# A change to a kernel

A Trainium2 kernel in raw Bass. Each change is traced through the code before it is run; then its result is given, and at the end why.

## The inputs

From the reference program:

~~~python
kernel_name = 'mk_decoder_postln_d2_seqx_r8_1e1409'
~~~

The reference program's inputs, by name, type and shape:

~~~text
x: float32 [32, 64, 256]
ctx_2048: float32 [32, 64, 256]
L0_attn_wq: float32 [2048, 256]
L0_attn_wk: float32 [512, 256]
L0_attn_wv: float32 [512, 256]
L0_attn_wo: float32 [256, 2048]
L0_xattn_w_in: float32 [192, 64]
L0_xattn_b_in: float32 [192]
L0_xattn_w_out: float32 [64, 64]
L0_xattn_b_out: float32 [64]
L0_xattn_w_ct: float32 [64, 64]
L0_xattn_b_ct: float32 [64]
L0_ffn_gate_w: float32 [256, 8]
L0_ffn_up_w: float32 [256, 1024]
L0_ffn_down_w: float32 [1024, 256]
L0_ffn_expert_weight: float32 [256, 256]
L0_ffn_ln_gamma: float32 [256]
L0_ffn_ln_beta: float32 [256]
L1_attn_w_qkv: float32 [256, 8192]
L1_attn_w_z: float32 [256, 4096]
L1_attn_w_b: float32 [256, 32]
L1_attn_w_a: float32 [256, 32]
L1_attn_conv_w: float32 [8192, 4]
L1_attn_dt_bias: float32 [32]
L1_attn_a_log: float32 [32]
L1_attn_norm_w: float32 [128]
L1_attn_w_out: float32 [4096, 256]
L1_xattn_gamma: float32 []
L1_ffn_gate_w: float32 [64, 256]
L1_ffn_w_gate: float32 [64, 96, 256]
L1_ffn_w_up: float32 [64, 96, 256]
L1_ffn_w_down: float32 [64, 256, 96]
~~~

## The kernel

This version passes the check below. Parts that the changes do not touch are left out, as marked.

~~~python
import itertools
from contextlib import ExitStack
import concourse.bass as bass
import numpy as np
from concourse import mybir
F32 = mybir.dt.float32
BF16 = mybir.dt.bfloat16
ALU = mybir.AluOpType
ACT = mybir.ActivationFunctionType
AX = mybir.AxisListType
P = 128
D = 256
# ... lines 13 to 15 left out
ROWS = SEQ * NSEQ
TILES = ROWS // P
LN_EPS = 1e-5
class Mem:
    closed = []
    def __init__(self, nc, ctx, stage):
        self.nc, self.ctx, self.stage, self.used = nc, ctx, stage, []
        ctx.callback(self.close)
    def close(self):
# ... lines 25 to 39 left out
class NormSems:
    def __init__(self, m, u):
        self.r, self.st, self.mv, self.var, self.rstd, self.out = (
# ... lines 43 to 52 left out
def norm_rstd(pool, s, mv, var, eps, power, rstd, turn, n):
# ... lines 54 to 56 left out
    for j in range(n):
        pool.wait_ge(s.var, turn * n + j + 1)
        pool.tensor_tensor(rstd[j], var[j], power, ALU.pow).then_inc(s.rstd, 1)
def norm_apply(dve, s, out, r, mv, rstd, turn, n, done=None):
    for j in range(n):
        dve.wait_ge(s.rstd, turn * n + j + 1)
        dve.tensor_scalar(out[j], r[j], mv[j][:, 0:1], rstd[j], ALU.subtract, ALU.mult)\
           .then_inc(done or s.out, 1)
def stage_lightning(nc, src, dst, A):
    H, HKV, DH = 16, 4, P
# ... lines 67 to 79 left out
    with ExitStack() as ctx:
# ... lines 81 to 86 left out
        ident = m.sb("ident", [P, P])
        power, eps = (m.sb(name, [P, 1]) for name in ("power", "eps"))
        U = range(SLOTS)
# ... lines 90 to 103 left out
        rstd = [m.sb(f"rstd{u}", [P, TS]) for u in U]
        bank = [[m.ps(f"bank{u}{k}") for k in range(4)] for u in U]
        BLOCK = 4
        ident_in, turn_in, wv_in, decay_in, wo_in = (m.sem(f"{name}_in") for name in ("ident", "turn", "wv", "decay", "wo"))
# ... lines 108 to 134 left out
        with nc.Block() as block:
            @block.sync
            def _(sp):
# ... lines 138 to 143 left out
                sp.dma_start(ident[:, :], A["ident"]).then_inc(ident_in, 16)
# ... lines 145 to 170 left out
            def _(pe):
                pe.wait_ge(ident_in, 16)
                for turn in range(TURNS):
                    for k, u in steps:
# ... lines 175 to 179 left out
                        if k == 0:
                            pe.wait_ge(x_in[u], turn * 16 + 16)
                            for c in range(DC):
                                for t in range(TS):
                                    last = pe.transpose(b[:, c * N + t * P:c * N + t * P + P],
                                                        x[u][:, t, c * P:c * P + P], ident[:, :])
# ... lines 186 to 253 left out
            def _(dve):
                dve.wait_ge(turn_in, 32)
                half = P // 2
                for turn in range(TURNS):
                    for k, u in steps:
# ... lines 259 to 275 left out
                        elif k == Y0:
# ... lines 277 to 284 left out
                            norm_apply(dve, ln[u], [y[u][:, t, :] for t in range(TS)], rs, mvs,
                                       [rstd[u][:, t:t + 1] for t in range(TS)], turn, TS)
            @block.gpsimd
            def _(pool):
# ... lines 289 to 291 left out
                for turn in range(TURNS):
                    for k, u in steps:
# ... lines 294 to 297 left out
                        elif k == Y0:
                            norm_rstd(pool, ln[u], [mv[u][:, t, :] for t in range(TS)],
                                      [var[u][:, t:t + 1] for t in range(TS)], eps[:, :], power[:, :],
                                      [rstd[u][:, t:t + 1] for t in range(TS)], turn, TS)
class Rows:
    K, E, CAP = 8, 64, 512
    BASE, RANKS = D, D + 4
    WIDTH = RANKS + E // 4
    TOP = 2 * E * CAP
    def __init__(self, m):
        self.row = m.sb("row", [P, TILES, self.WIDTH])
        self.weight = m.sb("weight", [P, TILES, self.E])
# ... lines 310 to 316 left out
def stage_banded(nc, src, ctxt, xc, ident, qd, kd, A, early_weights):
    H, DH, T, PARTS = 16, 8, D, 3
    QB, KB = T // P, T // P
# ... lines 320 to 322 left out
    SLOTS, RING, GROUP, LAG, FIRSTS, BEHIND = 4, 12, 4, 32, 4, 6
    UNITS = TILES * H
    SCALE = float(np.float32(1.0) / np.sqrt(np.float32(DH)))
    plan = {"prepare": -36, "split0": -35, "split1": -33, "split2": -31, "split3": -29, "split4": -27, "spread": -28, "gather": -17, "values": -2, "fetch": -8, "tops": 17, "turn": 21,
            "place": 22, "unload": 53, "sort": 55, "invert": 56, "ratio": 58, "wo": 63, "ct": 66, "close": 67, "store": 70}
    def timeline():
        for g in range(plan["prepare"], UNITS + plan["store"] - H + 1):
# ... lines 330 to 337 left out
            for what, offset in plan.items():
                if (g - offset) % H == 0 and 0 <= (g - offset) // H < TILES:
                    yield what, (g - offset) // H
    def since(n):
        return max(n, 0)
    with ExitStack() as ctx:
# ... lines 344 to 348 left out
        early, loads = [], [(ident[:, :], "ident"), (perm[:, :, :].rearrange("p a c -> p (a c)"), "perm")]
# ... lines 350 to 363 left out
        K = [m.sb(f"K{u}", [FULL, H, T], BF16) for u in range(SLOTS)]
# ... lines 365 to 370 left out
        oraw = [m.sb(f"oraw{u}", [P, 2, T]) for u in range(2)]
# ... lines 372 to 374 left out
        var, rstd = [m.sb(f"var{u}", [P, 1]) for u in range(2)], [m.sb(f"rstd{u}", [P, 1]) for u in range(2)]
        near = [m.ps(f"near{k_}", (P, 1024)) for k_ in range(2)]
        score = [m.ps(f"score{k_}") for k_ in range(2)]
        out, misc = m.ps("out"), m.ps("misc")
        early_in, weights_in, consts, bits_ready = m.sem("early_in"), m.sem("weights_in"), m.sem("consts_ready"), m.sem("bits_ready")
        x_in, first_in = m.sems("x_in", TILES), m.sem("first_in")
# ... lines 381 to 385 left out
        v_filled, v_ready = m.sem("v_filled"), m.sem("v_ready")
# ... lines 387 to 395 left out
        with nc.Block() as block:
            @block.sync
            def _(sp):
# ... lines 399 to 408 left out
                for what, t in timeline():
                    if what == "fetch":
# ... lines 411 to 414 left out
                        if t + 3 < TILES:
# ... lines 416 to 448 left out
            def _(pe):
                pe.wait_ge(early_in, 16 * len(early))
                held = None
                for what, n in timeline():
                    if what == "prepare":
# ... lines 454 to 456 left out
                        pe.matmul(misc[:, 0:T], w["xa_wq"][:, :], x[:, n, :], start=True, stop=True)
                        pe.matmul(misc[:, T:2 * T], w["xa_wk"][:, :], x[:, n, :], start=True, stop=True).then_inc(qk_filled, 1)
                        held = (qk_ready, since(n + 1))
                    elif what == "values":
# ... lines 461 to 465 left out
                        for b in range(KB):
                            cols = slice(b * P, b * P + P)
                            last = pe.matmul(misc[:, cols], x[:, n, cols], w["xa_wv"][:, :], start=True, stop=True)
                        last.then_inc(v_filled, 1)
# ... lines 470 to 487 left out
                    elif what == "turn":
# ... lines 489 to 491 left out
                        for i in range(QB):
                            last = pe.matmul(misc[0:PARTS * H, i * P:i * P + P], toppart[n % 2][:, i, :, :].rearrange("p c j -> p (c j)"),
# ... lines 494 to 525 left out
                    elif what == "sort":
# ... lines 527 to 529 left out
                        for i in range(2):
                            for a in range(2):
                                last = pe.matmul(misc[a * SEQ:a * SEQ + SEQ, (1 - i) * T:(1 - i) * T + T], perm[:, 1 - i, :],
                                                 oraw[n % 2][:, a, :], start=True, stop=True, skip_group_check=True)
                        last.then_inc(sort_filled, 1)
                        held = (o_ready, since(n + 1))
                    elif what == "wo":
# ... lines 537 to 539 left out
                        pe.matmul(misc[:, 0:T], w["xa_wo"][:, :], o[n % 2][:, :], start=True, stop=True).then_inc(wo_filled, 1)
                        held = (z_ready, since(n + 1))
                    elif what == "ct":
# ... lines 543 to 545 left out
                        pe.matmul(misc[:, 0:T], w["xa_wct"][:, :], gated[n % 2][:, :], start=True, stop=True).then_inc(ct_filled, 1)
                        held = (ln[n % 2].r, n // 2 + 1)
            @block.scalar
            def _(act):
# ... lines 550 to 552 left out
                for what, n in timeline():
                    if what == "prepare":
# ... lines 555 to 558 left out
                        act.activation(qk[u][:, 0, :], misc[:, 0:T], ACT.Identity, bias=bq[:, :], scale=SCALE)
                        act.activation(qk[u][:, 1, :], misc[:, T:2 * T], ACT.Identity, bias=bias["xa_bk"][:, :]).then_inc(qk_ready, 1)
                    elif what == "turn":
# ... lines 562 to 564 left out
                        act.copy(topT[n % 2][:, :], misc[0:PARTS * H, 0:T]).then_inc(topT_ready, 1)
# ... lines 566 to 571 left out
                    elif what == "unload":
# ... lines 573 to 575 left out
                        act.copy(oraw[n % 2][:, :, :].rearrange("p a q -> p (a q)"), out[:, :]).then_inc(oraw_ready, 1)
                    elif what == "wo":
# ... lines 578 to 582 left out
                        act.activation(z[n % 2][:, :], misc[:, 0:T], ACT.Relu, bias=bias["xa_bo"][:, :]).then_inc(z_ready, 1)
            @block.vector
            def _(dve):
                dve.wait_ge(weights_in, 16 * len(loads))
                for what, n in timeline():
# ... lines 588 to 597 left out
                    elif what == "values":
                        dve.wait_ge(v_filled, since(n + 1))
# ... lines 600 to 602 left out
                        for b in range(2):
                            dve.tensor_tensor(V[n % SLOTS][:, :, :, :].rearrange("p i (a b g) e -> p b (i a) g e", a=2, b=2)[:, b, :, :, 16 * b:16 * b + DH],
                                              misc[:, 0:T].rearrange("p (k b g d) -> p b k g d", b=2, g=4, d=DH)[:, b, :, :, :],
                                              bv[:, b * 32:b * 32 + 32].rearrange("p (g d) -> p g d", d=DH).unsqueeze(1).broadcast_to([P, 4, 4, DH]),
                                              ALU.add).then_inc(v_ready, 1)
                    elif what == "invert":
                        dve.wait_ge(sort_filled, since(n + 1))
                        dve.reciprocal(rden[u][:, 0:P], misc[:, T:T + P]).then_inc(rden_ready, 1)
                    elif what == "ratio":
                        dve.reciprocal(rden[u][:, P:T], misc[:, T + P:2 * T]).then_inc(rden_ready, 1)
# ... lines 613 to 615 left out
                        dve.tensor_tensor(o[u][:, :], misc[:, 0:T], rden[u][:, :], ALU.mult).then_inc(o_ready, 1)
                    elif what == "close":
                        dve.wait_ge(ct_filled, since(n + 1))
                        dve.scalar_tensor_tensor(out=r[u][:, :], in0=misc[:, 0:T], scalar=bias["xa_bct"][:, :],
                                                 in1=x[:, n, :], op0=ALU.add, op1=ALU.add).then_inc(ln[u].r, 1)
                        norm_stats(dve, ln[u], [r[u][:, :]], [st[u][:, :]], [mv[u][:, :]], waiter[u], n // 2, 1)
                    elif what == "store":
                        norm_apply(dve, ln[u], [x[:, n, :]], [r[u][:, :]], [mv[u][:, :]], [rstd[u][:, :]], n // 2, 1)
            @block.gpsimd
            def _(pool):
# ... lines 626 to 638 left out
                for what, n in timeline():
# ... lines 640 to 648 left out
                    elif what.startswith("split"):
# ... lines 650 to 659 left out
                        else:
                            pool.tensor_tensor(rest[u][:, :, :], left[:, :, :], part[u][:, i, :, :], ALU.subtract).then_inc(split_step, 1)
                        if (n, step) == (0, SPLITS - 1):
                            pool.wait_ge(weights_in, 16 * len(loads))
                            pool.tensor_copy(ident16[:, :], ident[:, :]).then_inc(bits_ready, 1)
                            pool.tensor_copy(band16[:, :], band[:, :]).then_inc(bits_ready, 1)
                        elif (n, step) == (1, SPLITS - 1):
                            prefill()
                    elif what == "tops":
                        pool.wait_ge(top_ready, since(n * H // 2 + H // 2))
                        if since(n - 1) > 0:
                            pool.wait_ge(topT_filled, since(n - 1))
                        left = top[u]
                        for i in range(PARTS):
                            if since(n * SPLITS + 2 * i) > 0:
                                pool.wait_ge(topsplit_step, since(n * SPLITS + 2 * i))
                            pool.tensor_copy(toppart[u][:, :, i, :], left[:, :, :]).then_inc(topsplit_step, 1)
                            if i + 1 < PARTS:
                                pool.wait_ge(topsplit_step, since(n * SPLITS + 2 * i + 1))
                                pool.tensor_tensor(toprest[u][:, :, :], left[:, :, :], toppart[u][:, :, i, :], ALU.subtract).then_inc(topsplit_step, 1)
                                left = toprest[u]
                    elif what == "wo":
                        pool.wait_ge(z_ready, since(n + 1))
                        if since(n - 1) > 0:
                            pool.wait_ge(ct_filled, since(n - 1))
                        pool.tensor_tensor(gated[u][:, :], z[u][:, :], c[:, n, :], ALU.mult).then_inc(gated_ready, 1)
                    elif what == "close":
                        norm_rstd(pool, ln[u], [mv[u][:, :]], [var[u][:, :]], eps[:, :], power[:, :], [rstd[u][:, :]], n // 2, 1)
class Split:
    TILES, PARTS, DH, WIDTH = 2, 3, 8, D
    SHAPE = [P, PARTS, 2, D]
    @classmethod
    def spread(cls, sp, part, qd, kd, u, sem, done, landed):
        for i in range(cls.PARTS):
            sp.wait_ge(sem, done + i + 1)
            for half, scratch, copies in ((0, qd, (i,)), (1, kd, (i, i + cls.PARTS) if i + 1 < cls.PARTS else (i,))):
                for row in copies:
                    sp.dma_start(scratch[u, row * cls.DH:row * cls.DH + cls.DH, :].rearrange("d (j c) -> j d c", c=cls.WIDTH),
                                 part[:, i, half, :]).then_inc(landed, 16)
def stage_cross(nc, xc, qd, kd, rows, xbuf, early_weights, A):
    H, DH, T, PARTS = 16, 8, D, 3
    QB, KB = T // P, T // P
    NEAR, FULL = PARTS * PARTS * DH, PARTS * PARTS * DH + PARTS
    SLOTS, RING, GROUP, LAG, FIRSTS = 4, 8, 4, 32, 8
    UNITS, HELD = TILES * H, Split.TILES
    SCALE = float(np.float32(1.0) / np.sqrt(np.float32(DH)))
    E, CHOSEN = Rows.E, Rows.K
    TOP = Rows.TOP
# ... lines 708 to 717 stand in the diff
                yield "S", g
            if "C" in main and 0 <= g - LAG < UNITS:
                yield "C", g - LAG
            if "V" in main and 0 <= g - LAG - 2 < UNITS and (g - LAG - 2) % GROUP == GROUP - 1:
                yield "V", (g - LAG - 2) // GROUP
            for what, offset in plan.items():
                if (g - offset) % H == 0 and 0 <= (g - offset) // H < TILES + (FLIPPED if what == "mid" else 0):
                    yield what, (g - offset) // H
    def head(n):
        j = n % H
        return j // 8 * 8 + j % 4 * 2 + j // 4 % 2
    def since(n):
        return max(n, 0)
    with ExitStack() as ctx:
        m = Mem(nc, ctx, "cf")
        ident, ident16 = m.sb("ident", [P, P]), m.sb("ident16", [P, P], BF16)
        ones16 = m.sb("ones16", [PARTS * H, T], BF16)
        power, eps, gamma = m.sb("power", [P, 1]), m.sb("eps", [P, 1]), m.sb("gamma", [P, 1])
        gate, triangle, ones = m.sb("gate", [P, DC, E]), m.sb("triangle", [P, P]), m.sb("ones", [P, P])
        queue, dest = m.sb("queue", [P, E]), m.sb("dest", [P, TILES])
        rest = [m.sb(f"rest{u}", [P, 2, T]) for u in PAIR]
        part = [m.sb(f"part{u}", [P, PARTS, 2, T], BF16) for u in PAIR]
        Q = [m.sb(f"Q{u}", [FULL, H, T], BF16) for u in range(SLOTS)]
        K = [m.sb(f"K{u}", [FULL, H, T], BF16) for u in range(SLOTS)]
        V = [m.sb(f"V{u}", [P, KB, H, 32]) for u in range(SLOTS)]
        top, toprest = ([m.sb(f"{n}{u}", [P, QB, H]) for u in PAIR] for n in ("top", "toprest"))
        toppart = [m.sb(f"toppart{u}", [P, QB, PARTS, H], BF16) for u in PAIR]
        topT = [m.sb(f"topT{u}", [PARTS * H, T], BF16) for u in PAIR]
        prob = [m.sb(f"prob{k_}", [P, KB, T]) for k_ in range(RING)]
        oraw, rden = [m.sb(f"oraw{u}", [P, 2, T]) for u in PAIR], [m.sb(f"rden{u}", [P, QB * H]) for u in PAIR]
        oT, r = ([m.sb(f"{n}{u}", [P, T]) for u in PAIR] for n in ("oT", "r"))
        st, mv = [m.sb(f"st{u}", [P, 6]) for u in PAIR], [m.sb(f"mv{u}", [P, 2]) for u in PAIR]
        waiter, var, rstd, shift = ([m.sb(f"{n}{u}", [P, 1]) for u in PAIR] for n in ("waiter", "var", "rstd", "shift"))
        yT = [m.sb(f"yT{u}", [P, DC, P]) for u in PAIR]
        ntop, total, rtotal = ([m.sb(f"{n}{u}", [P, 1]) for u in PAIR] for n in ("ntop", "total", "rtotal"))
        expd, chance, left, mask, before, chosen, spot, address = (
            [m.sb(f"{n}{u}", [P, E]) for u in PAIR] for n in ("expd", "chance", "left", "mask", "before", "chosen", "spot", "address"))
        top8, found = ([m.sb(f"{n}{u}", [P, CHOSEN]) for u in PAIR] for n in ("top8", "found"))
        to = [m.sb(f"to{u}", [P, CHOSEN], mybir.dt.uint32) for u in PAIR]
        near = [m.ps(f"near{k_}", (P, 1024)) for k_ in range(2)]
        score = [m.ps(f"score{k_}") for k_ in range(2)]
        out, misc = m.ps("out"), m.ps("misc")
        weights_in, route_in, consts, bits_ready = m.sem("weights_in"), m.sem("route_in"), m.sem("consts_ready"), m.sem("bits_ready")
        ones_in, ones_ready, v_zeroed, v_ones = m.sem("ones_in"), m.sem("ones_ready"), m.sem("v_zeroed"), m.sem("v_ones")
        first_in = m.sem("first_in")
        spread_in, gather_in, top_in = m.sems("spread_in", 2), m.sems("gather_in", SLOTS), m.sems("top_in", SLOTS)
        cast_ready, sub_ready, topsplit_step = m.sem("cast_ready"), m.sem("sub_ready"), m.sem("topsplit_step")
        v_filled, v_ready = m.sem("v_filled"), m.sem("v_ready")
# ... lines 766 to 781 left out
        with nc.Block() as block:
            @block.sync
            def _(sp):
# ... lines 785 to 798 left out
                for t, name in ((ident, "ident"), (gamma, "gamma")):
                    sp.dma_start(t[:, :], A[name]).then_inc(weights_in, 16)
                for what, t in timeline(SP_PLAN):
# ... lines 802 to 813 left out
                    elif what == "place":
                        s = t % SLOTS
                        if t == TILES - 1:
# ... lines 817 to 819 left out
                for u in PAIR:
                    sp.wait_ge(scattered[u], TILES // 2 * CHOSEN * 16)
            @block.tensor
            def _(pe):
# ... lines 824 to 829 left out
                for what, n in timeline(PE_PLAN, "SCV"):
# ... lines 831 to 848 left out
                            pe.wait_ge(ones_in, SLOTS * 16)
                        if j == 0:
                            pe.wait_ge(top_in[s], t // SLOTS * 16 + 16)
                        if since(n - 1) > 0:
                            pe.wait_ge(prob_ready, since(n - 1))
                        b = score[n % 2]
                        for i in range(KB):
                            last = pe.matmul(b[:, i * T:i * T + T], K[s][:, head(n), i * P:i * P + P], Q[s][:, head(n), :], start=True, stop=True)
                        last.then_inc(score_filled, 1)
                    elif what == "V":
                        t, g = n // GROUP, n % GROUP
                        a = g // 2
                        if g == 0:
                            pe.wait_ge(v_ready, 2 * t + 2)
                            if since(t) > 0:
                                pe.wait_ge(oraw_ready, since(t))
                        pe.wait_ge(prob_ready, since(n * GROUP + GROUP))
                        for i in range(KB):
                            for h in range(GROUP):
                                last = pe.matmul(out[32 * h:32 * h + 32, a * T:a * T + T], V[t % SLOTS][:, i, head(g * GROUP + h), :],
                                                 prob[(n * GROUP + h) % RING][:, i, :], start=g % 2 == 0 and i == 0,
                                                 stop=g % 2 == 1 and i == KB - 1, skip_group_check=True)
                        last.then_inc(out_filled, 1)
                    elif what == "mid":
                        take()
                        if n >= FLIPPED:
                            t = n - FLIPPED
                            pe.wait_ge(ln[t % 2].out, t // 2 + 1)
                            for k in range(DC):
                                last = pe.transpose(misc[:, k * P:k * P + P], rows.row[:, t, k * P:k * P + P], ident[:, :])
                            last.then_inc(yT_filled, 1)
                            held.append((yT_ready, since(t + 1)))
                        if n < TILES:
                            for b in range(KB):
                                last = pe.transpose(misc[:, T + b * P:T + b * P + P], xc[:, n, 1, b * P:b * P + P], ident[:, :])
                            last.then_inc(v_filled, 1)
                            held.append((v_ready, 2 * n + 2))
                    elif what == "turn":
                        if n == 0:
                            pe.wait_ge(bits_ready, 1)
                        pe.wait_ge(topsplit_step, n * SPLITS + SPLITS)
                        take((topT_ready, since(n + 1)))
                        for i in range(QB):
                            last = pe.matmul(misc[0:PARTS * H, i * P:i * P + P], toppart[n % 2][:, i, :, :].rearrange("p c j -> p (c j)"),
                                             ident16[:, :], start=True, stop=True)
                        last.then_inc(topT_filled, 1)
                    elif what == "sort":
                        pe.wait_ge(oraw_ready, since(n + 1))
# ... lines 897 to 904 stand in the diff
                        take((ln[n % 2].r, n // 2 + 1))
                        for i in range(QB):
                            last = pe.transpose(misc[:, i * P:i * P + P], oT[n % 2][:, i * P:i * P + P], ident[:, :])
                        last.then_inc(back_filled, 1)
                    elif what == "logits":
                        if n == 0:
                            pe.wait_ge(route_in, 16 * 4)
                        pe.wait_ge(yT_ready, since(n + 1))
                        take((exp_ready, since(n + 1)))
                        for k in range(DC):
                            last = pe.matmul(misc[:, T:T + E], yT[n % 2][:, k, :], gate[:, k, :], start=k == 0, stop=k == DC - 1)
                        last.then_inc(logits_filled, 1)
                    elif what == "number":
                        if n == 0:
                            pe.wait_ge(seen_blank, 1)
                        pe.wait_ge(mask_ready, since(n + 1))
                        take((spot_ready, since(n + 1)))
                        pe.matmul(misc[:, T + E:T + 2 * E], triangle[:, :], mask[n % 2][:, :], start=True, stop=False)
                        pe.matmul(misc[:, T + E:T + 2 * E], ones[:, :], before[n % 2][:, :], start=False, stop=True).then_inc(pos_filled, 1)
            @block.scalar
            def _(act):
                for what, n in timeline(ACT_PLAN, "C"):
                    u = n % 2
                    if what == "C":
                        act.wait_ge(score_filled, since(n + 1))
                        if since((n - RING) // GROUP + 1) > 0:
                            act.wait_ge(out_filled, since((n - RING) // GROUP + 1))
                        act.activation(prob[n % RING][:, :, :].rearrange("p i k -> p (i k)"), score[n % 2][:, :], ACT.Exp, scale=SCALE)\
                           .then_inc(prob_ready, 1)
                    elif what.startswith("cast"):
                        i = int(what[4:])
                        if n < HELD:
                            continue
                        if i == 0:
                            if n >= HELD + 2:
                                act.wait_ge(spread_in[u], (n - HELD - 2) // 2 * WRITES + WRITES)
                        else:
                            act.wait_ge(sub_ready, (n - HELD) * (PARTS - 1) + i)
                        act.copy(part[u][:, i, :, :], rest[u][:, :, :] if i else xc[:, n, :, :]).then_inc(cast_ready, 1)
                        if n == HELD and i == PARTS - 1:
                            act.wait_ge(ones_ready, 1)
                            for k in range(SLOTS):
                                act.dma_start(K[k][NEAR:FULL, :, :], ones16[:, :]).then_inc(ones_in, 16)
                            act.dma_start(gate[:, :, :], A["moe_gateT"].rearrange("(c p) e -> p c e", p=P)).then_inc(route_in, 16)
                            for table, name in ((triangle, "triangle"), (queue, "queue_base"), (dest, "dest_base")):
                                act.dma_start(table[:, :], A[name]).then_inc(route_in, 16)
                    elif what == "mid":
                        if n >= FLIPPED:
                            t = n - FLIPPED
                            act.wait_ge(yT_filled, since(t + 1))
                            if since(t - 1) > 0:
                                act.wait_ge(logits_filled, since(t - 1))
                            act.copy(yT[t % 2][:, :, :].rearrange("p k r -> p (k r)"), misc[:, 0:T]).then_inc(yT_ready, 1)
                        if n < TILES:
                            act.wait_ge(v_filled, since(n + 1))
                            act.wait_ge(v_ones, SLOTS)
                            if n >= SLOTS:
                                act.wait_ge(out_filled, since((n - SLOTS) * GROUP + GROUP))
                            for b in range(2):
                                act.copy(V[n % SLOTS][:, :, :, :].rearrange("p i (a g b) e -> p b (i a) g e", a=2, b=2)[:, b, :, :, 16 * b:16 * b + DH],
                                         misc[:, T:2 * T].rearrange("p (k g b d) -> p b k g d", g=4, b=2, d=DH)[:, b, :, :, :]).then_inc(v_ready, 1)
                    elif what == "turn":
                        act.wait_ge(topT_filled, since(n + 1))
                        if n >= 2:
                            act.wait_ge(top_in[(n - 2) % SLOTS], (n - 2) // SLOTS * 16 + 16)
                        act.copy(topT[u][:, :], misc[0:PARTS * H, 0:T]).then_inc(topT_ready, 1)
                    elif what == "unload":
                        act.wait_ge(out_filled, since(n * GROUP + GROUP))
                        if since(n - 1) > 0:
                            act.wait_ge(sort_filled, since(n - 1))
                        act.copy(oraw[u][:, :, :].rearrange("p a q -> p (a q)"), out[:, :]).then_inc(oraw_ready, 1)
                    elif what == "apply":
                        act.wait_ge(ln[u].r, n // 2 + 1)
                        act.wait_ge(shift_ready, since(n + 1))
                        act.activation(rows.row[:, n, 0:T], r[u][:, :], ACT.Identity, bias=shift[u][:, :], scale=rstd[u][:, :])\
                           .then_inc(ln[u].out, 1)
                    elif what == "exp":
                        act.wait_ge(ntop_ready, since(n + 1))
                        if since(n - 1) > 0:
                            act.wait_ge(chance_ready, since(n - 1))
                        act.activation(expd[u][:, :], misc[:, T:T + E], ACT.Exp, bias=ntop[u][:, :], accum_out=total[u][:, :])\
                           .then_inc(exp_ready, 1)
            @block.vector
            def _(dve):
                dve.wait_ge(weights_in, 16 * 2)
                for what, n in timeline(DVE_PLAN, "S"):
                    u = n % 2
                    count = [n * STEPS]
                    def chained(ins):
                        ins.then_inc(step, 1)
                        count[0] += 1
                        dve.wait_ge(step, count[0])
                    if what == "S":
                        if u:
                            t, j = n // H, head(n - 1)
                            dve.wait_ge(near_filled, since(n + 1))
                            if since((t - 1) * SPLITS) > 0:
                                dve.wait_ge(topsplit_step, since((t - 1) * SPLITS))
                            dve.tensor_reduce(top[t % 2][:, :, j:j + 3:2].rearrange("p i j -> p j i"),
# ... lines 1004 to 1010 stand in the diff
                        if since(n - 1) > 0:
                            dve.wait_ge(back_filled, since(n - 1))
                        dve.tensor_tensor(oT[u][:, :].rearrange("p (h d) -> p h d", d=DH), by_head[:, :, 0:DH],
                                          rden[u][:, :].unsqueeze(2).broadcast_to([P, QB * H, DH]), ALU.mult).then_inc(oT_ready, 1)
                    elif what == "close":
                        dve.wait_ge(back_filled, since(n + 1))
                        if n >= 2:
                            dve.wait_ge(ln[u].out, n // 2)
                        dve.scalar_tensor_tensor(out=r[u][:, :], in0=misc[:, 0:T], scalar=gamma[:, :], in1=xc[:, n, 0, :],
                                                 op0=ALU.mult, op1=ALU.add).then_inc(ln[u].r, 1)
                        norm_stats(dve, ln[u], [r[u][:, :]], [st[u][:, :]], [mv[u][:, :]], waiter[u], n // 2, 1)
                    elif what == "ntop":
                        dve.wait_ge(logits_filled, since(n + 1))
                        dve.tensor_reduce(ntop[u][:, :], misc[:, T:T + E], AX.X, ALU.max, negate=True).then_inc(ntop_ready, 1)
                    elif what == "choose":
                        dve.wait_ge(exp_ready, since(n + 1))
                        chained(dve.reciprocal(rtotal[u][:, :], total[u][:, :]))
                        dve.tensor_scalar(chance[u][:, :], expd[u][:, :], rtotal[u][:, 0:1], None, ALU.mult).then_inc(chance_ready, 1)
                        dve.wait_ge(chance_ready, since(n + 1))
                        dve.max(top8[u][:, :], chance[u][:, :]).then_inc(step, 1)
                        if n == 0:
                            dve.wait_ge(seen_blank, 1)
                        else:
                            if since(n - 1) > 0:
                                dve.wait_ge(pos_filled, since(n - 1))
                        dve.tensor_tensor(before[u][:, :], before[1 - u][:, :], mask[1 - u][:, :], ALU.add).then_inc(step, 1)
                        count[0] += 2
                        dve.wait_ge(step, count[0])
                        chained(dve.match_replace(left[u][:, :], top8[u][:, :], chance[u][:, :], -1.0))
                        dve.tensor_scalar(mask[u][:, :], left[u][:, :], 0.0, None, ALU.is_lt).then_inc(mask_ready, 1)
                        dve.wait_ge(mask_ready, since(n + 1))
                        if n == 0:
                            dve.wait_ge(rows_blank, 2)
                        dve.tensor_tensor_scan(rows.ranks(rows.row[:, n, :])[:, 4 * Rows.RANKS:4 * Rows.RANKS + E], ones[:, 0:E],
                                               mask[u][:, :], 0.0, ALU.mult, ALU.add).then_inc(step, 1)
                    elif what == "number":
                        count[0] += 5
                        if n == 0:
                            dve.wait_ge(route_in, 16 * 4)
                        pos = misc[:, T + E:T + 2 * E]
                        dve.wait_ge(pos_filled, since(n + 1))
                        dve.scalar_tensor_tensor(out=chosen[u][:, :], in0=pos, scalar=float(Rows.CAP), in1=mask[u][:, :],
                                                 op0=ALU.is_lt, op1=ALU.mult).then_inc(step, 1)
                        dve.tensor_tensor(spot[u][:, :], queue[:, :], pos, ALU.subtract).then_inc(spot_ready, 1)
                        count[0] += 1
                        dve.wait_ge(step, count[0])
                        dve.wait_ge(spot_ready, since(n + 1))
                        chained(dve.tensor_tensor(address[u][:, :], spot[u][:, :], chosen[u][:, :], ALU.mult))
# ... lines 1059 to 1063 left out
                        if n >= 2:
                            dve.wait_ge(scattered[u], n // 2 * CHOSEN * 16)
                        dve.tensor_scalar(to[u][:, :], found[u][:, :], -1.0, float(TOP), ALU.mult, ALU.add).then_inc(to_ready, 1)
            @block.gpsimd
            def _(pool):
# ... lines 1069 to 1074 left out
                def prefill():
# ... lines 1076 to 1084 left out
                    pool.tensor_copy(ident16[:, :], ident[:, :]).then_inc(bits_ready, 1)
                    pool.memset(rows.row[:, :, Rows.BASE + 1:Rows.RANKS], 0.0).then_inc(rows_blank, 1)
                for what, n in timeline(POOL_PLAN):
# ... lines 1088 to 1101 left out
                    elif what == "tops":
# ... lines 1103 to 1118 left out
                    elif what == "rstd":
                        norm_rstd(pool, ln[u], [mv[u][:, :]], [var[u][:, :]], eps[:, :], power[:, :], [rstd[u][:, :]], n // 2, 1)
                        pool.wait_ge(ln[u].rstd, n // 2 + 1)
                        pool.tensor_scalar(shift[u][:, :], mv[u][:, 0:1], rstd[u][:, 0:1], -1.0, ALU.mult, ALU.mult).then_inc(shift_ready, 1)
                    elif what.startswith("send"):
# ... lines 1124 to 1129 left out
def stage_moe(nc, xc, dst, qd, kd, xbuf, ytok, A):
    E, K, CAP = Rows.E, Rows.K, Rows.CAP
    QB = CAP // P
    WIDTH = Rows.WIDTH
    U32 = mybir.dt.uint32
    with ExitStack() as outer:
# ... lines 1136 to 1139 left out
        ident, rank = m.sb("ident", [P, P]), m.sb("rank", [P, K])
        weight = m.sb("share", [P, TILES, K])
# ... lines 1142 to 1150 left out
        def early_weights(sp):
            sp.dma_start(ident[:, :], A["ident"]).then_inc(consts_in, 16)
# ... lines 1153 to 1157 left out
        with ExitStack() as ctx:
            m = Mem(nc, ctx, "exp")
            AHEAD, INPUTS, RESULTS = 4, 3, 3
            cur = [[m.sb(f"cur{a}{s}", [P, QB], U32) for s in S] for a in range(AHEAD)]
            SLOTS, RING, SCALED = 7, 4, 2
# ... lines 1163 to 1174 left out
            waiter, var, rstd, shift = ([m.sb(f"{n}{u}", [P, 1]) for u in range(RING)] for n in ("waiter", "var", "rstd", "shift"))
# ... lines 1176 to 1197 left out
            with nc.Block() as block:
                @block.sync
                def _(sp):
# ... lines 1201 to 1227 left out
                    for t in range(TILES + 2):
                        if t + SLOTS < TILES:
# ... lines 1230 to 1235 left out
                    for u in range(RING):
                        sp.wait_ge(stored[u], len(range(u, TILES, RING)) * 16)
                @block.tensor
                def _(pe):
                    def turn_over(i):
                        for s in S:
# ... lines 1242 to 1244 left out
                            for c in range(DC):
                                for b in range(QB):
                                    last = pe.transpose(pxy[s][c][:, b * P:b * P + P], xg[i % INPUTS][s][:, b, c * P:c * P + P], ident[:, :])
# ... lines 1248 to 1279 left out
                    for t in range(TILES):
# ... lines 1281 to 1292 left out
                def _(act):
# ... lines 1294 to 1319 left out
                    def diagonals(t):
# ... lines 1321 to 1323 left out
                        for k in range(TURNED):
                            last = act.mul(diag[t % RING][:, k, :], ident[:, :], weight[:, t, SCALED + k:SCALED + k + 1])
# ... lines 1326 to 1328 left out
                    for t in range(TILES):
                        u = t % RING
                        if t + RING < TILES:
# ... lines 1332 to 1335 left out
                        act.activation(out[u][:, :], part[u][:, :], ACT.Identity, bias=shift[u][:, :], scale=rstd[u][:, :])\
                           .then_inc(ln[u].out, 1)
                @block.vector
                def _(dve):
# ... lines 1340 to 1378 left out
                    dve.wait_ge(weight_ready, TILES)
                    for first in range(0, TILES, 2):
# ... lines 1381 to 1402 left out
                def _(pool):
# ... lines 1404 to 1418 left out
                    for t in range(TILES):
# ... lines 1420 to 1422 left out
                        norm_rstd(pool, ln[u], [mv[u][:, :]], [var[u][:, :]], eps[:, :], power[:, :], [rstd[u][:, :]], t // RING, 1)
                        pool.wait_ge(ln[u].rstd, t // RING + 1)
                        pool.tensor_scalar(shift[u][:, :], mv[u][:, 0:1], rstd[u][:, 0:1], -1.0, ALU.mult, ALU.mult).then_inc(shift_ready, 1)
# ... lines 1426 to 1434 left out
class DeltaState:
    def __init__(self, m):
        self.ident, self.ones = m.sb("ident", [P, P]), m.sb("ones", [P, P])
# ... lines 1438 to 1440 left out
        self.beta, self.gsum = m.sb("beta", [P, TILES, 32]), m.sb("gsum", [P, TILES, 32])
def stage_delta(nc, xc, state, weights, weights_held, scan, xbuf, ytok, qd, kd, A):
    NK, NV, DH, KS = 16, 32, P, 4
# ... lines 1444 to 1447 left out
    S = N // SEQ
# ... lines 1449 to 1452 left out
    with ExitStack() as outer:
        m = Mem(nc, outer, "gd")
        ident, ones, xT, beta, gsum = state.ident, state.ones, state.xT, state.beta, state.gsum
# ... lines 1456 to 1458 left out
        with ExitStack() as ctx:
            m = Mem(nc, ctx, "mlp")
            I, E, RING = 1024, 8, 4
            IC, PAIR, HALF = I // P, range(2), TS // 2
# ... lines 1463 to 1474 left out
            var, rstd, waiter = ([[m.sb(f"{n}{j}{t}", [P, 1]) for t in range(TS)] for j in PAIR] for n in ("var", "rstd", "waiter"))
# ... lines 1476 to 1518 left out
            number = {event: k for k, event in enumerate(fills)}
            def place(event):
                return bank[number[event] % RING]
            def emptied(event):
                k = number[event] - RING
# ... lines 1524 to 1528 left out
            def full(event):
                return number[event] + 1
            Mem.clear(nc)
            with nc.Block() as block:
# ... lines 1533 to 1544 left out
                def _(pe):
                    for event in order():
# ... lines 1547 to 1553 left out
                        if what == "turn":
                            for t in range(TS):
                                last = pe.transpose(b[:, t * P:t * P + P], x[s][:, t, i * P:i * P + P], ident[:, :])
# ... lines 1557 to 1573 left out
                        elif what == "flip":
# ... lines 1575 to 1577 left out
                            for c in range(DC):
                                for t in range(HALF):
                                    last = pe.transpose(pt[i][:, (c * HALF + t) * P:(c * HALF + t) * P + P],
                                                        xc[:, s * TS + i * HALF + t, 0, c * P:c * P + P], ident[:, :])
# ... lines 1582 to 1647 left out
                def _(dve):
# ... lines 1649 to 1653 left out
                    for event in order():
# ... lines 1655 to 1666 left out
                        elif what == "down":
# ... lines 1668 to 1677 left out
                            dve.wait_ge(ln[0].rstd, turn + 1)
                            dve.scalar_tensor_tensor(out=r1[i][:, :], in0=centred[i][:, :], scalar=rstd[0][i][:, :], in1=xb[u][:, i, :],
                                                     op0=ALU.mult, op1=ALU.add).then_inc(ln[1].r, 1)
                            norm_stats(dve, ln[1], [r1[i][:, :]], [st[1][i][:, :]], [mv[1][i][:, :]], waiter[1][i], turn, 1)
                            norm_apply(dve, ln[1], [xc[:, turn, 0, :]], [r1[i][:, :]], [mv[1][i][:, :]], [rstd[1][i][:, :]], turn, 1)
# ... lines 1683 to 1711 left out
                def _(pool):
# ... lines 1713 to 1721 left out
                    for event in order():
# ... lines 1723 to 1734 left out
                        elif what == "down":
                            for j in PAIR:
                                norm_rstd(pool, ln[j], [mv[j][i][:, :]], [var[j][i][:, :]], eps[:, :], power[:, :], [rstd[j][i][:, :]], s * TS + i, 1)
# ... lines 1738 to 1744 left out
        weights_held.close()
        with ExitStack() as ctx:
# ... lines 1747 to 1753 left out
            after = m.sb("after", [P, SEQ])
            join = m.sb("join", [P, LEVELS, SEQ])
            eye, eye16 = m.sb("eye", [P, SEQ]), m.sb("eye16", [P, SEQ], BF16)
            bcur, gcur = m.sb("bcur", [P, REP, TILES]), m.sb("gcur", [P, REP, TILES])
            gi = m.sb("gi", [P, REP, TILES, SEQ])
            ex = m.sb("ex", [P, REP, TILES, SEQ])
# ... lines 1760 to 1781 left out
            U = m.sb("U", [P, 2, REP, TS // 2, DH])
# ... lines 1783 to 1785 left out
            waiter = m.sb("waiter", [P, TILES])
            st, mv = m.sb("st", [P, TILES, 6]), m.sb("mv", [P, TILES, 2])
            var, rstd = m.sb("var", [P, TILES]), m.sb("rstd", [P, TILES])
# ... lines 1789 to 1804 left out
            SPLIT = range(Split.TILES)
# ... lines 1806 to 1837 left out
            RING = len(FILLS)
# ... lines 1839 to 1876 left out
            THIRDS = (slice(0, 6), slice(6, 11), slice(11, TILES))
# ... lines 1878 to 1880 left out
            with nc.Block() as block:
                @block.sync
                def _(sp):
                    def gates(k):
                        rows = scan[bass.ds(k * REP, REP), :].rearrange("h (s t i) -> s h t i", s=2, i=SEQ)
                        for s in range(2):
                            for h in range(REP):
                                sp.dma_start(gi[s * SEQ:s * SEQ + SEQ, h, :, :], rows[s][h].unsqueeze(0).broadcast_to([SEQ, TILES, SEQ]))\
# ... lines 1889 to 1955 left out
                def _(pe):
# ... lines 1957 to 1970 left out
                    def steps():
                        for what, n in events("tensor"):
# ... lines 1973 to 2006 left out
                            elif what in ("KT", "QT"):
                                pe.wait_ge(silued[what[0]], at(n))
                                for t in range(TS):
                                    last = pe.transpose(b[:, t * P:t * P + P], kq[j][:, int(what == "QT"), t * P:t * P + P], ident[:, :])
# ... lines 2011 to 2020 left out
                            elif what in ("VT0", "VT1"):
                                h = int(what[2])
                                pe.wait_ge(silued[f"V{h}"], at(n))
                                for t in range(TS):
                                    last = pe.transpose(b[:, t * P:t * P + P], vu[j][:, h, t * P:t * P + P], ident[:, :])
# ... lines 2026 to 2064 left out
                            elif what in ("OT0", "OT1"):
                                v = int(what[2])
                                pe.wait_ge(og_ready[v], at(n))
                                for block in range(PAIRS // 2):
                                    last = pe.transpose(bu[v][:, block * P:block * P + P], og[:, v, block, :], ident[:, :])
# ... lines 2070 to 2124 left out
                def _(act):
# ... lines 2126 to 2130 left out
                    def steps(planned):
                        for what, n in planned:
# ... lines 2133 to 2189 left out
                            elif what in ("ttc0", "ttc1", "ttc2", "ttc3", "ttc4"):
                                act.wait_ge(tt_filled, at(n, LEVELS, int(what[3]) + 1))
                                act.copy(Tt[:, :, :].rearrange("p q i -> p (q i)"), btt[:, :]).then_inc(tt_ready, 1)
                                if n == ALL - 1 and what == "ttc3":
                                    act.wait_ge(ln.out, Split.TILES)
# ... lines 2195 to 2239 left out
                def _(dve):
# ... lines 2241 to 2247 left out
                    def normed(n):
                        for pair in (2 * n, 2 * n + 1):
                            each = range(2 * pair, 2 * pair + 2)
                            norm_apply(dve, ln, [xc[:, t, 0, :] for t in each], [xc[:, t, 0, :] for t in each], [mv[:, t, :] for t in each],
                                       [rstd[:, t:t + 1] for t in each], pair, 2)
# ... lines 2253 to 2368 left out
                def _(pool):
                    small = [P, TS]
                    def normed(n):
                        for pair in (2 * n, 2 * n + 1):
                            each = range(2 * pair, 2 * pair + 2)
                            norm_rstd(pool, ln, [mv[:, t, :] for t in each], [var[:, t:t + 1] for t in each], eps[:, :], power[:, :],
                                      [rstd[:, t:t + 1] for t in each], pair, 2)
# ... lines 2376 to 2497 left out
def constants():
    c = {"ident": np.eye(P, dtype=np.float32)}
# ... lines 2500 to 2506 left out
    decay = np.where(gap >= 0, np.exp(-lam[:, None, None] * gap), 0).astype(np.float32)
# ... lines 2508 to 2517 left out
    c["after"] = np.tile((i[None, :] > i[:, None]).astype(np.float32), (2, 1))
# ... lines 2519 to 2521 left out
    c["dest_base"] = (128 * np.arange(P)[:, None] + 8 * np.arange(TILES)[None, :] - 1).astype(np.float32)
# ... lines 2523 to 2565 left out
def build(nc, arrays):
# ... lines 2567 to 2576 left out
    with ExitStack() as ctx:
        rows = Mem(nc, ctx, "rows")
        xc = rows.sb("xc", [P, TILES, 2, D])
        with ExitStack() as delta:
# ... lines 2581 to 2583 left out
            stage_banded(nc, x[1], A["ctxt"], xc, state.ident, qd, kd, A, weights.loads(A))
# ... lines 2585 to 2600 left out
~~~

## The check

Each version is built for the chip and then run in the instruction-level simulator with its race detector on. The run must end, and the outputs must be finite and agree with the reference within bounds. A version can fail by a data race, a semaphore race, a deadlock, NaN or inf, wrong values, a read of memory that it has not written, or a refusal by the build. The simulator fills memory that was never written with NaN and refuses most reads of bytes that still belong to an earlier tile.

## Change 1, to the kernel above

~~~diff
--- before.py
+++ after.py
@@ -708,10 +708,10 @@
     PAIR = range(2)
     SP_PLAN = {"spread": -36, "gather": -15, "place": 27}
     PE_PLAN = {"mid": 13, "turn": 25, "sort": 52, "back": 55, "logits": 64, "number": 75}
-    ACT_PLAN = {"cast0": -44, "cast1": -42, "cast2": -40, "mid": 14, "turn": 26, "unload": 50, "apply": 59, "exp": 66}
-    DVE_PLAN = {"ratio": 53, "close": 56, "ntop": 65, "choose": 67, "number": 76}
-    POOL_PLAN = {"sub0": -43, "sub1": -41, "tops": 18, "rstd": 57, **{f"send{k}": 78 + 2 * k for k in range(CHOSEN)}}
-    FLIPPED = 3
+    ACT_PLAN = {"cast0": -44, "cast1": -42, "cast2": -40, "mid": 13, "turn": 25, "unload": 50, "apply": 58, "exp": 65}
+    DVE_PLAN = {"ratio": 52, "close": 55, "ntop": 64, "choose": 66, "number": 75}
+    POOL_PLAN = {"sub0": -43, "sub1": -41, "tops": 18, "rstd": 56, **{f"send{k}": 77 + 2 * k for k in range(CHOSEN)}}
+    FLIPPED, KEPT = 3, H // 2 * (DH + 1)
     def timeline(plan, main=""):
         for g in range(min(0, *plan.values()), UNITS + max(plan.values()) + 1):
             if "S" in main and 0 <= g < UNITS:
@@ -897,8 +897,9 @@
                         take((oT_ready, since(n + 1)))
                         for a in range(2):
                             for i in range(QB):
-                                k = (2 * i + a) * P
-                                last = pe.transpose(misc[:, k:k + P], oraw[n % 2][:, a, i * P:i * P + P], ident[:, :])
+                                k = (2 * i + a) * KEPT
+                                last = pe.matmul(misc[:, k:k + KEPT], oraw[n % 2][:, a, i * P:i * P + P],
+                                                 ident[:, :].rearrange("p (h e) -> p h e", e=2 * DH)[:, :, 0:DH + 1], start=True, stop=True)
                         last.then_inc(sort_filled, 1)
                     elif what == "back":
                         pe.wait_ge(oT_ready, since(n + 1))
@@ -1004,7 +1005,7 @@
                                               near[n // 2 % 2][:, :].rearrange("p (a i k) -> p a i k", a=2, i=QB),
                                               AX.X, ALU.max, negate=True).then_inc(top_ready, 1)
                     elif what == "ratio":
-                        by_head = misc[:, :].rearrange("p (h e) -> p h e", e=2 * DH)
+                        by_head = misc[:, 0:4 * KEPT].rearrange("p (h e) -> p h e", e=DH + 1)
                         dve.wait_ge(sort_filled, since(n + 1))
                         dve.reciprocal(rden[u][:, :].unsqueeze(2), by_head[:, :, DH:DH + 1]).then_inc(rden_ready, 1)
                         dve.wait_ge(rden_ready, since(n + 1))
~~~

### Trace

**Step 1. The hunks.**
- Hunk 1: in `stage_cross`, ACT `mid`, `turn`, `apply`, `exp`, five DVE offsets, and POOL `rstd` and `send` move one slot earlier. `PE_PLAN` and `SP_PLAN` stand. New name `KEPT` = 16 // 2 * 9 = 72.
- Hunk 2: PE `sort` replaces four 128-column transposes into `misc` with four matmuls of 72 columns at `k = (2 * i + a) * KEPT`; the moving operand is a strided view of `ident`.
- Hunk 3: DVE `ratio` reads `misc[:, 0:4 * KEPT]` as heads of 9 columns.

**Step 2. Does the matmul compute the same numbers?** lhsT is `oraw[n % 2][:, a, i * P:i * P + P]`, K=128, M=128 queries. The moving view of `ident` is [128, 8, 9], columns 16h+e with e in 0..8. The Trainium skill's tensor engine page gives `lhsT.T @ rhs`, so output column 9h+e holds oraw partition 16h+e. The old transpose put that at 16h+e. For i=0, a=0 the columns are 0..71; i=0, a=1 gives 72..143; i=1, a=0 gives 144..215; i=1, a=1 gives 216..287. Together 288 = 4*72, without overlap.

**Step 3. Does the reader agree?** `by_head` has 288/9 = 32 heads. Index is (2i+a)*8+h, the same as the old (2i+a)*128/16+h. Columns `0:DH` are values; `DH:DH + 1` is the denominator, kept by `0:DH + 1`. `rden` is [P, 32], and `oT` viewed as 32 by 8 matches. No column from 288 up is read by `ratio`.

**Step 4. Could dropped rows poison the sum?** A matmul multiplies rows 9..15 of each block by zero, so a NaN there would spread. `oraw` is a copy of all of `out`, and `out` is the product with all 32 columns of `V`. The fill of V is in lines left out, but the PE `V` matmul already reads all 32 columns in the passing version, where unwritten bytes would be NaN and fail. The rows are finite, and finite times zero adds nothing. The product with 1.0 is one term in fp32, so rounding is not a concern.

**Step 5. Is the operand legal?** The moving operand is SBUF fp32 with partitions from dim 0, 72 elements, under 512. The output lies inside one 2 KiB bank (288*4 = 1152 bytes). The output AP is [128, 72] while the moving one is [128, 8, 9]; element counts agree. Whether the builder demands equal ranks is not shown; the Trainium skill does not say. This remains a small open risk.

**Step 6. Written bits in `misc`.** Each matmul has `start=True, stop=True`. The PSUM page says such a start clears bits over the bank but not data. Open accumulations in this bank are `logits` (k = 0, 1) and `number` (two matmuls), each issued consecutively on PE; `sort` cannot fall between them. Values left by the first of the four sort matmuls stay readable after the next.

**Step 7. Does narrowing the area or moving readers open a race in `misc`?** PE order modulo 16 is logits 0, sort 4, back 7, turn 9, number 11, mid 13. Sort overlaps logits columns 256..287. `logits` holds `(exp_ready, since(n + 1))`, and `exp` waits on `ntop_ready`, so both readers are finished before sort writes. Sort holds `oT_ready`; back holds `ln[n % 2].r`; turn holds `topT_ready`; number holds `spot_ready`; mid holds `yT_ready` and `v_ready`. The body of `take` is left out but unchanged. These orders rest on semaphore counts, not plan offsets.

**Step 8. Do readers in the same slot as PE deadlock?** Tile 0 first.
- Slot 13: PE issues `mid` after S13; ACT `mid` waits `v_filled` 1. PE never needs that result until its next `take`, so nothing loops.
- Slot 25: PE `turn` needs six-step `topsplit_step` work from POOL slot 18; ACT `turn` then waits `topT_filled`. No C exists yet.
- Slot 52: PE does S52, C20, then `sort`, which needs `oraw_ready` from ACT slot 50, itself needing V index 3 at slot 49. DVE `ratio` waits `sort_filled`. S52 on DVE is even and does nothing.
- Slot 55: DVE S55 waits `near_filled` 56, which PE S55 issues before `back`; `back` needs `oT_ready` from slot 52. `close` then follows.
- POOL slot 56 takes `rstd` after `close`, ACT slot 58 `apply`, PE and ACT slot 61 flipped `mid`.
- Slot 64: PE `logits`, DVE `ntop`; slot 65 ACT `exp`; slot 66 DVE `choose`; slot 75 PE and DVE `number`; slot 77 `send0`.
Each dependency points to an earlier slot, or to PE in the same slot.

**Step 9. Can ACT blocked in its new slot stop PE?** At slot 65 ACT has issued C33 and waits for ntop of slot 64. PE at slot 64 issues C32, which waits `prob_ready` 31, from ACT slot 62. PE at slot 66 needs C32 of ACT slot 64. The lag holds for a middle tile too: at g = 13+16n PE C(g-32) needs only ACT slot g-2. V at 37+4v needs prob 4v+4, from slot 35+4v.

**Step 10. POOL rearrangement.** Sends now fall at residues 13, 15, 1, 3, 5, 7, 9, 11; sub0 is 5, sub1 7, tops 2, rstd 8. In slot residue 7 sub1 precedes the send in dict order, and that send serves a tile whose `to_ready` came at slot 43+16n against 55+16n. ACT cast2 at residue 8 waits sub1 of residue 7, ahead of `rstd`. `rstd` waits on close at 7, whose chain reaches only ACT residues 1 and 2.

**Step 11. Counts and buffer reuse.** `step` uses `n * STEPS`, choose adding five and number starting at five. Choose n at 66+16n, number n at 75+16n and choose n+1 at 82+16n keep their order. `r[u]` is guarded by `ln[u].out` n//2; `yT` by `logits_filled`; `expd` and `total` by `chance_ready`; `oT` by `back_filled`; `to` by `scattered`, whose sends end at 59+16n before number at 75+16n. `shift[u]` for n follows close n, which waited for apply n-2.

**Step 12. Last trips.** Flipped `mid` runs to n = TILES+2 at g = UNITS+45, within ACT's range of UNITS+65. The last send is at 91+UNITS-16, within POOL's range to UNITS+91. Nothing is cut off.

**Step 13. Weighing.** No fault was found. The riskiest new access is the write of `misc` columns 0..287 over logits still being read by `exp`; sort's `take` on the held `exp_ready` closes it. The remaining doubt is the unseen shape check on the matmul's 2-D output against its 3-D moving operand. The forecast is that the version passes.

Verdict before the run: it passes the check (chance of passing: 88 in 100).

### Result

The version failed with a data race.

~~~text
PsumBankConflict: PSUM bank conflict (core 0): Activation READ(cf_misc) and the earlier PE WRITE(cf_misc) both use PSUM bank 7, partitions 0-31, and nothing orders them: the earlier instruction is PE instruction #26536 and engine Activation is only synchronized with PE instructions through #26534.
Prior Instruction I-55079 :  PE Matmult out=[dt.float32@cf_misc_set+384:[[512, 128], [1, 128]]] in=[dt.float32@cf_ident_set:[[128, 128], [1, 128]], dt.float32@rows_xc_set+1920:[[8192, 128], [1, 128]]] start_tensor_calc=True stop_tensor_calc=True is_transpose=True tile_size=(128, 128) tile_position=(0, 0)  update:S[cf_v_filled]++1
Current Instruction I-57482 : ACT TensorCopy wait:S[cf_yT_filled]>=1 out=[dt.float32@cf_yT0_set:[[256, 128], [1, 256]]] in=[dt.float32@cf_misc_set:[[512, 128], [1, 256]]]  update:S[cf_yT_ready]++1
~~~

## Trying a fix

ACT's copy `misc[:, 0:T]` to `yT0` waits only for `yT_filled` 1, synchronizing it through PE #26534. The earlier write, #26536 at `misc` column 384, reads `xc` offset 1920 = 3*512 + 256 + 128: tile 3, b=1, signalling `v_filled`. PE `mid` n=3 issues both fills in slot 13+48=61 after one `take`. Previously ACT copied in slot 62, after C30 had waited for `score_filled` 31, incremented after that `mid`. `"mid": 13` in `ACT_PLAN` removes this cover: C29 in slot 61 waits only for 30, incremented before `mid`. Different columns share the bank. A repair can order the copy after both fills. Waiting for `v_filled` there keeps the new plan. The other moved readers wait for the last write of their fill; only `mid` makes two fills per `take`.

~~~diff
--- before.py
+++ after.py
@@ -954,4 +954,6 @@
                             t = n - FLIPPED
                             act.wait_ge(yT_filled, since(t + 1))
+                            if n < TILES:
+                                act.wait_ge(v_filled, since(n + 1))
                             if since(t - 1) > 0:
                                 act.wait_ge(logits_filled, since(t - 1))
~~~

At n=3 the copy now waits for `v_filled` 4, the increment carried by #26536, so both fills are finished. PE issues the second fill without waiting for `yT_ready`, so no cycle arises. For n >= TILES there is no second fill and the wait is skipped. Later bank writes still pass `take`. Semaphore counts and space stay unchanged. A second fault in the moved slots or the 72-column matmuls could still show, but none was found. Chance of passing: 91 in 100.

The patched version passed the check.

The run confirms that with the added wait the whole changed version passes, the 72-column matmuls included; it was not run on a chip. The patch cures the fault: the copy follows both fills. It gives up only the overlap of that copy with the V transposes, which was the hazard. The old `v_filled` wait below is now redundant for n from `FLIPPED` on; for n = 0 to 2 the new wait is not reached, so the old one is still needed. That `take` guards later writes rests on its left-out body. No other printed place needs mending.

## Why change 1 failed

The deciding rule, from the Trainium skill's PSUM page and borne out by the message, is that engines must be ordered by bank and quadrant, not by column.

Before the change the protection was indirect: `act.wait_ge(score_filled, since(n + 1))` of the preceding `C` counted a matmul that PE issued after `mid`, and matmuls complete in program order.

On a chip. The harm comes when the two accesses overlap: `PSUM_COLLISION` and wrong reads.

The trace in hindsight. Step 7 failed. It listed that `mid` holds `yT_ready` and `v_ready` and concluded: "These orders rest on semaphore counts, not plan offsets." `take` orders the readers before the next PE step; it says nothing about the two halves of one `mid`. Step 8 reached the place, "slot 61 flipped `mid`", and tested it only for deadlock.

The printed code was enough: ACT's branch waited for `v_filled` only after the `yT` copy, and running n = 3 in the old slot and the new one shows which `score_filled` count ACT had seen.

Step 10 is also inexact: the chain of `close` reaches beyond ACT residues 1 and 2, since `dve.wait_ge(ln[u].out, n // 2)` needs `apply` at residue 10, though of tile n-2 and so harmless. Step 8's "six-step" count is not supported either: the `tops` branch of `stage_cross` and its `SPLITS` are left out, and the printed `tops` branch of `stage_banded` makes five steps (three copies and two subtractions). The outcome does not turn on it. Step 13 named the wrong risk, and one that was not new, since the old transposes wrote the logits columns too; the `exp_ready` hold does close it. Its remaining doubt, the shape check, is settled: the patched version builds and passes.

To carry over. When a plan offset moves a PSUM reader earlier, find which earlier waits in its queue covered the writer's remaining work, and check every write to that bank, including those issued after the semaphore the reader waits on.
